# A change to a kernel

A Trainium2 kernel in raw Bass. Each change is traced through the code before it is run; then its result is given, and at the end why.

## The inputs

From the reference program:

~~~python
kernel_name = 'mk_gnn_preln_d4_gnn_r8_1a58f6'
~~~

The reference program's inputs, by name, type and shape:

~~~text
x: float32 [1250, 512]
src: int32 [40000]
dst: int32 [40000]
edge_attr_20: float32 [40000, 20]
edge_attr_4: float32 [40000, 4]
edge_type_32: int32 [40000]
edge_weight: float32 [40000]
edge_weight1: float32 [40000, 1]
L0_gnn_bases: float32 [8, 512, 512]
L0_gnn_w_comp: float32 [32, 8]
L0_gnn_h_bias: float32 [512]
L1_gnn_W1: float32 [512, 512]
L1_gnn_b1: float32 [512]
L1_gnn_W2: float32 [512, 512]
L1_gnn_b2: float32 [512]
L2_gnn_w_in2f_s: float32 [128, 32]
L2_gnn_w_in2f_v: float32 [128, 32]
L2_gnn_W1: float32 [20, 32]
L2_gnn_b1: float32 [32]
L2_gnn_W2: float32 [32, 192]
L2_gnn_b2: float32 [192]
L2_gnn_w_f2o1_s: float32 [64, 128]
L2_gnn_w_f2o1_v: float32 [64, 128]
L2_gnn_w_f2o2_s: float32 [128, 128]
L2_gnn_w_f2o2_v: float32 [128, 128]
L3_gnn_label: int32 [1]
L3_gnn_W1_l: float32 [512, 512]
L3_gnn_W1_r: float32 [512, 512]
L3_gnn_b1: float32 [512]
L3_gnn_W2_l: float32 [512, 512]
L3_gnn_W2_r: float32 [512, 512]
L3_gnn_b2: float32 [512]
~~~

## The kernel

This version passes the check below. Parts that the changes do not touch are left out, as marked.

~~~python
import concourse.bass as bass
from concourse import mybir
from contextlib import ExitStack
P = 128
NODES, FEAT, EDGES = 1250, 512, 40000
BLOCKS = -(-NODES // P)
LAST = NODES - (BLOCKS - 1) * P
HALF = BLOCKS // 2
KIN = FEAT // P
CHUNKS = 320
REAL_CHUNKS = -(-EDGES // P)
TAIL = EDGES - (REAL_CHUNKS - 1) * P
BASES, RELS = 8, 32
WIN = 12
WINDOWS = -(-NODES // WIN)
DSTP = WINDOWS * WIN + 4
AWIN = WIN * BLOCKS
HOTW = max(P, AWIN)
SPREAD = BASES * WIN
FULL_QUADS = REAL_CHUNKS // 4
REST = REAL_CHUNKS - 4 * FULL_QUADS
RING = 8
# ... lines 23 to 28 stand in the diff
SLOTS = RADIALS * QUAD * QUAD * P
ROW = 32
ZROW = 128
FILLS = 21
YCOL, RCUT, DSTC, SRCC = 20, 24, 25, 26
# ... lines 34 to 63 left out
def graph_layers(nc, src, dst, dst_next, etype, norm, attr, x, bases, w_comp, h_bias, g_w1, g_b1, g_w2, g_b2,
                 m_ws, m_wv, m_w1, m_b1, m_w2, m_b2, m_os, m_ov, m_qs, m_qv,
                 s_w1l, s_w1r, s_b1, s_w2l, s_w2r, s_b2, out):
# ... lines 67 to 75 left out
    with ctx:
        def sb(scope, name, shape, dt):
            return scope.enter_context(nc.sbuf_tensor(name, shape, dt))
        def sem(name):
            return ctx.enter_context(nc.semaphore(name))
# ... lines 81 to 85 left out
        src_i = sb(ctx, "src_i", [P, CHUNKS], i32)
# ... lines 87 to 95 left out
        idx_s = sb(ctx, "idx_s", [P, 2, QUAD * QUAD], i32)
# ... lines 97 to 108 left out
        turn = sb(ctx, "turn", [P, 2], f32)
# ... lines 110 to 114 left out
        coef = sb(coef_scope, "coef", [P, CHUNKS, BASES], f32)
# ... lines 116 to 118 left out
        idx = sb(part, "idx", [P, 2, 2 * RING], i32)
        hit = sb(part, "hit", [P, 2, QUAD, WIN], f32)
# ... lines 121 to 127 left out
        spread = sb(shared, "spread", [P, 2, QUAD, BASES, WIN], f32)
# ... lines 129 to 133 left out
        wc_blk = sb(part, "wc_blk", [P, QUAD * BASES], f32)
        wc_part = sb(part, "wc_part", [P, 3, QUAD * BASES], bf16)
# ... lines 136 to 153 left out
        att = sb(part, "att", [P, 2, QUAD, ROW], f32)
        part.close()
        z_scope.close()
# ... lines 157 to 162 stand in the diff
        x_low = [z[:, 2, 0:KIN, m * P:(m + 1) * P] for m in range(HALF)]
        x_add = [z[:, 1, 0:KIN, m * P:(m + 1) * P] for m in range(HALF)]
# ... lines 165 to 186 left out
        py = sb(late, "py", [P, 2, QUAD, 2 * HID], f32)
# ... lines 188 to 195 left out
        wa = sb(late, "wa", [P, KIN, FEAT], f32)
        seg_i = sb(late, "seg_i", [1, PLACES], i32)
        wb = sb(late, "wb", [P, KIN, FEAT], f32)
# ... lines 199 to 205 left out
        at = sb(late, "at", [P, 2, QUAD, QUAD, ROW], f32)
# ... lines 207 to 231 left out
        ps_all = ctx.enter_context(nc.psum_tensor("ps", [P, 8, 512], f32))
        ps = [ps_all[:, i, :] for i in range(8)]
        acc = ps_all[:, 3:8, :].rearrange("p i n -> p (i n)")
        def semaphores(names):
            return [sem(n) for n in names.split()]
        ld_tab, ld_wc, ld_bias, st_h, st_zero, ld_w12, st_u, ld_mp, ld_mq, ld_x1 = semaphores(
            "ld_tab ld_wc ld_bias st_h st_zero ld_w12 st_u ld_mp ld_mq ld_x1")
        ld_x = semaphores("ld_xp0 ld_xp1 ld_xp2 ld_xp3 ld_xp4")
        ld_et, ld_norm, row_ok, sel_ok, et_ok, et_pe, wc_ok, wc_up, wc_low = semaphores(
# ... lines 241 to 247 stand in the diff
        u_in = [sem(f"u_in{i}") for i in range(RING)]
        const, zero_ok, cnt_in, hit_ok, g_o, ga_o, z_zero, z_zero_a, et_hot, win_out, win_pe, cnt_pe, coef_pe, coef_ok, fit_ok = semaphores(
            "const zero_ok cnt_in hit_ok g_o ga_o z_zero z_zero_a et_hot win_out win_pe cnt_pe coef_pe coef_ok fit_ok")
# ... lines 251 to 261 stand in the diff
            "adj_act adj_ok deg_pe deg_ok deg_sq dis_ok bias_ok low_ok")
        h_row, tr_pe, ht_ok, lin_pe, hi_ok, agg_pe, pr_pe, out_ok = semaphores(
            "h_row tr_pe ht_ok lin_pe hi_ok agg_pe pr_pe out_ok")
        u_pe, u_ev, t_pe, t_act, h_pe, h_act, h_ok, w_pe, y_ok, p_ok, v_ok, m_ok, m_pe, agg_ok, pre_ok = semaphores(
            "u_pe u_ev t_pe t_act h_pe h_act h_ok w_pe y_ok p_ok v_ok m_ok m_pe agg_ok pre_ok")
# ... lines 267 to 273 stand in the diff
        def ht_of(q):
            return q if q < BLOCKS else q + TURNED
        OCT = 2 * QUAD
        OCTS = REAL_CHUNKS // OCT
# ... lines 278 to 280 left out
        TILES = BASES * KIN
# ... lines 282 to 284 left out
        assert JOINS[1] + TILES == EARLY and LOWER == EARLY + TILES and REAL_CHUNKS == OCTS * OCT + 1
# ... lines 286 to 292 left out
        def counted(i):
            return max(0, min(REAL_CHUNKS, (i + 1 - COUNT_FROM) * REAL_CHUNKS // COUNTED))
# ... lines 295 to 297 left out
            return len([1 for t, n in ORDERED if t <= s]) - EARLY_N - 1
        LOW_OCT, LOW_APART = counted(tile_end(LOWER + 6)) // OCT + 1, 5
# ... lines 300 to 306 stand in the diff
            with eng.Fori(first, n - last) as i:
                body(i)
            for i in range(n - last, n):
                body(i)
# ... lines 311 to 323 left out
        def loaded(r, rpar):
# ... lines 325 to 329 left out
        def in_reg(eng, value):
            return value if isinstance(value, int) else eng.to_reg(value)
        def after(eng, s, value):
            if not isinstance(value, int) or value > 0:
                eng.wait_ge(s, value)
        block = ctx.enter_context(nc.Block())
        @block.sync
        def _(sp):
            sp.dma_start(dst_i[:, :], dst).then_inc(ld_tab, 16)
            sp.dma_start(src_i[:, :], src).then_inc(ld_tab, 16)
            sp.dma_start(next_i, dst_next).then_inc(ld_next, 16)
# ... lines 341 to 347 left out
            for q in range(QUAD):
                sp.dma_start(wc_blk[RELS * q:RELS * (q + 1), BASES * q:BASES * (q + 1)], w_comp).then_inc(ld_wc, 16)
# ... lines 350 to 353 left out
            for i in range(FILLS):
# ... lines 355 to 358 left out
                sp.dma_start(slots[i * SLOTS // FILLS:(i + 1) * SLOTS // FILLS, :].rearrange(
                                 "(p a r) c -> p a (r c)", p=P, r=ZROW // ROW),
# ... lines 361 to 377 stand in the diff
                sp.dma_start(w1_blk[HID * c:HID * c + RAD, h], m_w1).then_inc(ld_mp, 16)
                sp.dma_start(w2_blk[h, P * c:P * (c + 1)], m_w2).then_inc(ld_mp, 16)
                sp.dma_start(b1_c[h, :], m_b1).then_inc(ld_mp, 16)
            sp.dma_start(b2_f[:, 0, :], m_b2.to_broadcast([3, P])).then_inc(ld_mp, 16)
            def sorted_quad(qn, par):
# ... lines 383 to 386 left out
                sp.dma_start(at[:, par, :, :, :].rearrange("p s c w -> p (s c w)"),
                             slots[bass.ds(qn * QUAD * QUAD * P, QUAD * QUAD * P), :].rearrange(
# ... lines 389 to 392 left out
            sp.dma_start(os_t[0:2 * HID, :], m_os).then_inc(ld_mq, 16)
            for i in range(2):
                sp.dma_start(ov_t[2 * HID * i:2 * HID * (i + 1), :], m_ov).then_inc(ld_mq, 16)
            sp.dma_start(qs_t, m_qs).then_inc(ld_mq, 16)
            sp.dma_start(qv_t, m_qv).then_inc(ld_mq, 16)
            sp.wait_ge(out_ok, AGG[2])
            for t, w in ((wa, s_w1l), (wb, s_w1r)):
                sp.dma_start(t[:, :, :], w.rearrange("(k p) f -> p k f", p=P)).then_inc(ld_w3, 16)
            sp.dma_start(b_a[:, 0:KIN], s_b1).then_inc(ld_w3, 16)
            sp.dma_start(b_b[:, :], s_b2.to_broadcast([P, FEAT])).then_inc(ld_w3, 16)
            def sorted_pair(i):
                for par in range(2):
                    sorted_quad(2 * i + par, par)
# ... lines 406 to 414 stand in the diff
            for par in range(2):
                sp.wait_ge(st_o[par], 16 * BLOCKS // 2)
        @block.scalar
        def _(act):
# ... lines 419 to 426 left out
            def row_slot(q, n):
                after(act, tr_pe, q - RING_H + 1)
# ... lines 429 to 439 left out
            def spread_by_node(lap, banks):
                act.wait_ge(node_pe, lap + 1)
# ... lines 442 to 445 left out
            def turned(lap, to, function):
                for i in range(TURNED):
                    k, (a, b) = i % KIN, GROUPS[i // KIN]
                    act.wait_ge(out_ok, AGG[lap] + i + 1)
# ... lines 450 to 453 left out
            clear(zk[3][:, BLOCKS * FEAT:BASES * DSTP], BASES * DSTP - BLOCKS * FEAT)
            clear(zk[2][:, 0:BASES * DSTP // 2], BASES * DSTP // 2)
# ... lines 456 to 475 left out
            def take_block(m):
                if m < HALF - 1:
                    act.wait_ge(half_pe, m + 1)
# ... lines 479 to 482 left out
            def source_pair(p):
                if p >= PAIRS:
                    act.wait_ge(a_pe, 2 * (p - PAIRS) + 2)
# ... lines 486 to 500 left out
            act.wait_ge(edges_done, 1)
# ... lines 502 to 505 left out
            for t in range(EARLY + KIN, UPPER):
                base_tile(t)
                if t == JOINS[2] + TILES - 1 + KIN:
                    take_block(2)
                    for k in range(2):
                        act.dma_start(w1_t[k], g_w1[k * P:(k + 1) * P, :]).then_inc(ld_w1, 16)
# ... lines 512 to 518 left out
                if t == LOWER + KIN + 2:
                    m = BLOCKS - 1
                    act.dma_start(x_high[m - HALF][0:LAST, :], x[m * P:m * P + LAST, :]).then_inc(ld_xh, 16)
                    for k in range(2, KIN):
                        act.dma_start(w1_t[k], g_w1[k * P:(k + 1) * P, :]).then_inc(ld_w1, 16)
                while pairs <= REAL_CHUNKS // 2 and 2 * (pairs - PAIRS) + 2 <= counted(tile_end(t - KIN + 1) - 1):
                    source_pair(pairs)
                    pairs += 1
            assert pairs == REAL_CHUNKS // 2 + 1
# ... lines 528 to 533 left out
            for i in range(BLOCKS + 4):
# ... lines 535 to 547 left out
                if i >= 4:
                    n = UPPER_FIRST[i - 4]
                    if i == 4:
                        act.wait_ge(deg_ok, 1)
                        nc.scalar.activation(dis[:, :], deg[:, :], ACT.Sqrt, bias=1.0).then_inc(deg_sq, 1)
# ... lines 553 to 561 stand in the diff
            act.wait_ge(ld_w12, 48)
            turned(0, ht, ACT.Relu)
            for n in range(BLOCKS):
# ... lines 565 to 580 left out
            def radial(st, r, par, s8):
# ... lines 582 to 586 left out
                if more(r + 1) and s8 % QUAD == 3:
                    half = (s8 // QUAD + 1) % 2 * QUAD
                    act.wait_ge(near_pe, 2 * (r + 1) + 2)
                    after(act, m_ok, st - 3)
                    nc.scalar.activation(u[:, half:half + QUAD, 0, :], ps[2].rearrange("p (s f) -> p s f", f=P), ACT.Copy)\
                        .then_inc(near_ev, 1)
                if valid(st + 1):
# ... lines 594 to 596 left out
                    after(act, m_ok, st)
# ... lines 598 to 602 left out
                if more(r + 1) and s8 % QUAD == 0:
                    act.wait_ge(t_pe, r + 2)
                    after(act, h_pe, r + 1)
# ... lines 606 to 621 left out
            act.wait_ge(ld_mq, 16 * 5)
# ... lines 623 to 667 left out
            act.wait_ge(ld_w3, 64)
# ... lines 669 to 672 left out
        def _(pool):
# ... lines 674 to 694 left out
            def copy_indices(at_chunk, par):
                nc.gpsimd.tensor_copy(idx[:, par, :], src_i[:, bass.ds(at_chunk, 2 * RING)]).then_inc(idx_ok, 1)
            def gather_lap(i, par, first, chunks=2 * RING):
                at_chunk = i * 4 * RING + par * 2 * RING
                indexed = in_reg(pool, i * 2 + par + 1)
                for c in range(chunks):
                    used = in_reg(pool, at_chunk + c - RING + 1)
                    pool.wait_ge(fit_ok, 1)
                    if not first or c >= RING:
                        pool.wait_ge(z_pe, used)
                    if c == 0:
                        pool.wait_ge(idx_ok, indexed)
                    if c == RING and chunks == 2 * RING:
                        copy_indices(at_chunk + 2 * RING, 1 - par)
                    nc.gpsimd.indirect_dma_start(
                        out=gath[:, c % RING, :], out_offset=None, in_=h_rows,
                        in_offset=bass.IndirectOffsetOnAxis(ap=idx[:, par, c:c + 1], axis=0))\
                        .then_inc(gathered[c % RING], 16)
            def rest_of_program(skip):
                pool.wait_ge(rank_ok, 1)
                pool.wait_ge(st_zero, 16 * FILLS)
                def copy_slots(chunk, turn_of):
                    nc.gpsimd.tensor_copy(idx_s[:, turn_of, :], slot_i[:, bass.ds(chunk, QUAD * QUAD)]).then_inc(att_ok, 1)
                def scatter_lap(i, turn_of, chunks=2 * OCT):
                    copied = in_reg(pool, i + 1)
# ... lines 720 to 736 stand in the diff
                    for turn_of in range(2):
                        scatter_lap(i * 2 + turn_of, turn_of)
# ... lines 739 to 746 stand in the diff
                               allow_small_or_imprecise_dtypes=True)
                nc.gpsimd.memset(w1_blk[:, :], 0.0)
                nc.gpsimd.memset(w2_blk[:, :], 0.0).then_inc(cnt_zero, 1)
                pool.wait_ge(st_u, 16 * BLOCKS)
                def gather_dst(st, par, s8):
                    if not valid(st):
                        return
                    there, used = in_reg(pool, lap16(st, s8)), in_reg(pool, st - RING + 1)
                    pool.wait_ge(st_u, 16 * BLOCKS)
                    pool.wait_ge(ld_at[s8 // QUAD], there)
                    after(pool, m_ok, used)
                    if s8 % QUAD == 1 and not (isinstance(st, int) and st < QUAD):
                        last = (s8 - 2) % RING
                        pool.wait_ge(u_in[last], in_reg(pool, lap_u(st - 2, last, QUAD - skip)))
                        pool.sem_inc(at_free, 1)
                    at_i = at[:, s8 // QUAD, s8 % QUAD, :, :].bitcast(i32)
                    for c in range(skip, QUAD):
                        nc.gpsimd.indirect_dma_start(
                            out=u[:, s8, c + 1 - skip, :], out_offset=None, in_=u_rows,
                            in_offset=bass.IndirectOffsetOnAxis(ap=at_i[:, c, DSTC:DSTC + 1], axis=0))\
# ... lines 767 to 774 left out
            with pool.If(pool.value_load(fits[0:1, 0:1], min_val=0, max_val=1) == 1):
# ... lines 776 to 782 left out
                gather_lap(LAPS, 1, False, REAL_CHUNKS - LAPS * 4 * RING - 2 * RING)
                rest_of_program(1)
            with pool.Else():
# ... lines 786 to 799 stand in the diff
            mm = nc.tensor.matmul
            pe.wait_ge(const, 2)
# ... lines 802 to 814 left out
            for i in range(2 * SLICES):
# ... lines 816 to 822 left out
                for g in range(half * ETS // 2, (half + 1) * ETS // 2):
                    for w in range(3):
                        last = mm(ps[j % 3][:, g * QUAD * BASES:(g + 1) * QUAD * BASES],
# ... lines 826 to 832 left out
            def add_edges(bank, h_slot, s_of):
                for k in range(KIN):
                    last = mm(bank[:, k * SPREAD:(k + 1) * SPREAD], gath[:, h_slot, k * P:(k + 1) * P],
                              s_of.rearrange("p b d -> p (b d)"), start=True, stop=True)
                return last
            def edge_chunk(c):
                if c % QUAD == 0:
                    pe.wait_ge(spread_ok, c // QUAD + 1)
                pe.wait_ge(gathered[c % RING], 16 * (c // RING) + 16)
                if c >= QUAD:
                    pe.wait_ge(z_add, c - QUAD + 2)
                add_edges(ps[c % QUAD], c % RING, spread[:, c // QUAD % 2, c % QUAD, :, :]).then_inc(z_pe, 1)
# ... lines 845 to 854 left out
            def base_product(i, in_order):
# ... lines 856 to 858 left out
                if t == JOINS[n]:
                    if in_order and n < HALF - 2:
                        pe.wait_ge(z_add, DONE_BY[n] + 1)
                    elif in_order and n == 3:
                        pe.wait_ge(z_add, REAL_CHUNKS)
                    elif not in_order or n >= HALF:
                        pe.wait_ge(edges_done, 1)
# ... lines 866 to 870 left out
                elif t == JOINS[n] + TILES - 1:
                    last.then_inc(half_pe, 1)
            with pe.If(fit == 1):
                for c in range(REAL_CHUNKS):
# ... lines 875 to 880 left out
                for i in range(due(REAL_CHUNKS - 1), EARLY_N):
                    base_product(i, True)
# ... lines 883 to 891 stand in the diff
                    pe.wait_ge(h_row, q + 1)
                    after(pe, ht_ok, ht_of(q) - 1)
# ... lines 894 to 898 left out
                def product(p, turned, n, w, ht=ht):
                    r = rows(n)
                    pe.wait_ge(ht_ok, turned)
                    after(pe, split_ok, p - 1)
                    for k in range(KIN):
                        last = mm(ps[6 + p % 2][0:r, :], ht[:, k, n * P:n * P + r], w[k], start=(k == 0), stop=(k == KIN - 1))
                    last.then_inc(lin_pe, 1)
                def aggregate(lap, n, bank, order=range(BLOCKS)):
                    r = rows(n)
                    for i, s in enumerate(order):
                        if n == 0:
                            if lap == 0:
                                pe.wait_ge(adj_ok, i + 1)
                            pe.wait_ge(split_ok, lap * BLOCKS + (UPPER_FIRST.index(s) if lap == 0 else i) + 1)
# ... lines 913 to 916 left out
                def aggregate_turned(lap, i, bank, order=range(BLOCKS)):
                    k, (a, b) = i % KIN, GROUPS[i // KIN]
                    for j, s in enumerate(order):
                        if i == 0:
                            if lap == 0:
                                pe.wait_ge(adj_ok, j + 1)
                            pe.wait_ge(split_ok, lap * BLOCKS + (UPPER_FIRST.index(s) if lap == 0 else j) + 1)
# ... lines 924 to 927 left out
                def by_node_rows(column, banks):
                    for n in range(BLOCKS):
                        r, a = rows(n), n % 4 * P
                        last = mm(ps[banks[n // 4]][:, a:a + r], column[0:r, n:n + 1].broadcast_to([r, P]), ident[0:r, 0:r],
                                  start=True, stop=True)
                    last.then_inc(node_pe, 1)
                def group_done(layer, n):
                    return HT[layer] + KIN * ([n * P < b for a, b in GROUPS].index(True) + 1)
                def weight(t):
                    return [t[:, k, :] for k in range(KIN)]
                for i in range(BLOCKS + 1):
# ... lines 939 to 942 left out
                    if i == 1:
                        pe.wait_ge(ld_w1, 16 * KIN)
                    if i == 2:
                        pe.wait_ge(deg_ok, 1)
                    if i:
                        product(i - 1, i, UPPER_FIRST[i - 1], w1_t)
# ... lines 949 to 952 left out
                for i in range(TURNED):
                    if i == 1:
                        pe.wait_ge(node_ok, 1)
                    after(pe, out_ok, i - 3)
# ... lines 957 to 963 stand in the diff
                    if n == 0:
                        pe.wait_ge(split_ok, 2 * BLOCKS)
                    after(pe, u_ev, n - 1)
# ... lines 967 to 970 left out
                for n in range(BLOCKS + 2):
                    if n < BLOCKS:
                        after(pe, out_ok, AGG[1] + n - 3)
                        aggregate(1, n, ps[(3 + TURNED + n) % 4])
                    if n == 2:
                        pe.wait_ge(ld_mu, 32)
# ... lines 977 to 984 left out
                def message(st, r, par, s8):
                    if more(r + 1) and s8 % QUAD == 2:
                        pe.wait_ge(y_ok, r + 2)
                        pe.wait_ge(act_o, 3 * (r + 1) + 1)
                        for q in range(QUAD):
                            last = mm(ps[2][:, q * P:(q + 1) * P], dst_b[:, q, :].broadcast_to([P, P]), ident_b[:, :],
# ... lines 991 to 999 left out
                    if valid(st + 1):
                        rn, rpar = (r + (s8 + 1) // QUAD - s8 // QUAD, (s8 + 1) // QUAD % 2)
                        pe.wait_ge(h_ok, rn + 1)
                        after(pe, m_ok, st)
                        q = (s8 + 1) % QUAD
                        mm(ps[1 - par][:, :], ones_b[:, :], b2_r[:, :].unsqueeze(1).broadcast_to([P, QUAD, P]),
# ... lines 1006 to 1008 left out
                    if more(r + 1) and s8 % QUAD == 0:
                        rpar = (s8 // QUAD + 1) % 2
                        pe.wait_ge(ld_at[rpar], loaded(r + 1, rpar))
# ... lines 1012 to 1043 left out
                pe.wait_ge(ld_mq, 16 * 5)
                pe.wait_ge(agg_ok, HALF)
                pe.wait_ge(q_x, 1)
                for n in range(-2, BLOCKS + 3):
                    if n + 2 < BLOCKS:
                        m = n + 2
                        r = rows(m)
                        after(pe, q_ev, m)
# ... lines 1052 to 1055 left out
                    if 0 <= n + 1 < BLOCKS:
# ... lines 1057 to 1059 left out
                        after(pe, q_act, m)
# ... lines 1061 to 1066 left out
                    if 0 <= n < BLOCKS:
                        r = rows(n)
                        pe.wait_ge(q_ok, n + 1)
                        after(pe, q_x, n + 1)
# ... lines 1071 to 1077 left out
                    if n == 3:
                        pe.wait_ge(ld_w3, 64)
                    if 0 <= n - 3 < BLOCKS:
                        product(2 * BLOCKS + n - 3, HT[3] + n - 2, n - 3, weight(wa))
# ... lines 1082 to 1084 left out
                for i in range(TURNED):
# ... lines 1086 to 1088 left out
                    after(pe, out_ok, AGG[2] + i - 1)
                    aggregate_turned(2, i, ps[i % 2])
                    for c in range(KIN):
# ... lines 1092 to 1101 stand in the diff
                    aggregate(3, n, ps[n % 2])
                    for k in range(KIN):
                        last = mm(ps[2 + n % 2][0:r, :], ht2[:, k, n * P:n * P + r], wb[:, k, :],
                                  start=(k == 0), stop=(k == KIN - 1))
                    last.then_inc(pr_pe, 1)
            def count(t):
                pe.wait_ge(hot_ok, t + 1)
# ... lines 1109 to 1112 left out
                if t >= 2:
                    pe.wait_ge(a_add, t)
                mm(ps[5 + t % 2 * 2][:, 0:AWIN], hot_s[:, t // 2 % PAIRS, t % 2, :], hot_d[:, t % QUAD, 0:AWIN], start=True, stop=True)\
                    .then_inc(a_pe, 1)
            def degrees():
                pe.wait_ge(cnt_done, 4)
# ... lines 1119 to 1123 left out
            def base_products(in_order, between):
# ... lines 1125 to 1127 left out
                for j in LAST_ORDER:
# ... lines 1129 to 1134 left out
                    last.then_inc(half_pe, 1)
# ... lines 1136 to 1141 left out
            with pe.Else():
                pe.sem_inc(a_pe, REAL_CHUNKS)
                for k in range(BLOCKS):
                    rank(k)
                for i in range(EARLY_N):
# ... lines 1147 to 1153 stand in the diff
        @block.vector
        def _(dve):
            v = nc.vector
# ... lines 1157 to 1193 left out
            v.tensor_scalar(win_f, dst_i[0:1, :], 0.0, float(DSTP - WIN), ALU.max, ALU.min).then_inc(win_out, 1)
            v.tensor_scalar(win_i[0:1, :], dst_i[0:1, :], 0.0, float(DSTP - WIN), ALU.max, ALU.min)
            v.tensor_scalar(tmp_i, src_i[:, :], P - 1, None, ALU.bitwise_and).then_inc(dve_o, n_v.up())
# ... lines 1197 to 1199 left out
            v.tensor_scalar(tmp_i, src_i[:, :], 7, None, ALU.logical_shift_right).then_inc(dve_o, n_v.up())
# ... lines 1201 to 1209 left out
            dve.wait_ge(ld_next, 16)
# ... lines 1211 to 1292 left out
            def make_spread(g, par):
                dve.wait_ge(hit_ok, g + 1)
                v.tensor_tensor(spread[:, par, :, :, :],
                                hit[:, par, :, :].unsqueeze(2).broadcast_to([P, QUAD, BASES, WIN]),
                                coef[:, bass.ds(g * QUAD, QUAD), :].unsqueeze(3).broadcast_to([P, QUAD, BASES, WIN]),
                                ALU.mult).then_inc(spread_ok, 1)
            def add_chunk(t, bank, w):
                dve.wait_ge(z_pe, t + 1)
                dve.wait_ge(z_add, t + 1)
                zw = z[:, :, :, bass.ds(w, WIN)]
                v.tensor_tensor(zw, zw, bank[:, 0:KIN * SPREAD].rearrange("p (k b d) -> p k b d", k=KIN, b=BASES), ALU.add)\
                    .then_inc(z_add, 1)
            def add_quad(g, par, further, chunks=QUAD, beside_chunk=None):
                w = load4(win_i[0:1, bass.ds(g * QUAD, QUAD)], DSTP - WIN)
                for q in range(chunks):
                    if q == 3 and further:
                        dve.wait_ge(z_pe, g * QUAD + QUAD)
# ... lines 1310 to 1316 left out
            def rank_begin(i):
                if i == 0:
                    v.memset(start_k[:, 0:1], -float(OFFSET))
                    v.tensor_scalar(blk_i, src_i[:, :], 7, None, ALU.logical_shift_right).then_inc(dve_o, n_v.up())
# ... lines 1321 to 1416 left out
            with dve.If(fit == 1):
                v.memset(turn[:, 0:1], 0.0).then_inc(z_add, 1)
# ... lines 1419 to 1426 left out
                add_quad(FULL_QUADS - 1, 1, False)
                add_quad(FULL_QUADS, 0, False, REST)
# ... lines 1429 to 1435 stand in the diff
                        dve.wait_ge(g_o, c * (1 + 2 * WINDOWS) + k * 2 + 1)
                        v.tensor_scalar(hit[:, 0, 0, :], iota_w[:, 0:WIN], one_off[:, 0:1], None, ALU.is_equal).then_inc(g_o, 1)
                        dve.wait_ge(g_o, c * (1 + 2 * WINDOWS) + k * 2 + 2)
                        v.tensor_scalar(one_off[:, 0:1], one_off[:, 0:1], -float(WIN), None, ALU.add).then_inc(g_o, 1)
# ... lines 1440 to 1452 stand in the diff
            v.memset(cnt_f[:, CLEARED:], 0.0).then_inc(dve_o, n_v.up())
            def make_hot(t, slot):
                v.tensor_scalar(hot_d[:, slot, 0:AWIN], iota_a[:, 0:AWIN], acol[:, bass.ds(t, 1)], None, ALU.is_equal)\
                    .then_inc(hot_ok, 1)
            def count_oct(g, further=OCT, chunks=OCT):
                w = load4(win_i[0:1, bass.ds(g * OCT, OCT)], DSTP - WIN)
                for q in range(chunks):
                    t = g * OCT + q
                    dve.wait_ge(a_pe, t + 1)
                    dve.wait_ge(a_add, t + 1)
                    cw = cnt[:, :, bass.ds(w[q], WIN)]
                    v.tensor_tensor(cw, cw, ps[5 + q % 2 * 2][:, 0:AWIN].rearrange("p (d s) -> p s d", s=BLOCKS), ALU.add)\
                        .then_inc(a_add, 1)
                    if q < further:
                        make_hot(t + QUAD, q % QUAD)
                    low, apart = divmod(t - LOW_OCT * OCT, LOW_APART)
# ... lines 1469 to 1484 left out
            def sum_blocks():
                dve.wait_ge(tile_pe, UPPER - KIN)
                v.tensor_tensor(cnt_sum[:, :, :], cnt[:, 0:HALF, 0:NODES], cnt[:, HALF:BLOCKS, 0:NODES], ALU.add).then_inc(cnt_done, 1)
                dve.wait_ge(cnt_done, 1)
                v.tensor_tensor(cnt_sum[:, 0:2, :], cnt_sum[:, 0:2, :], cnt_sum[:, 2:4, :], ALU.add).then_inc(cnt_done, 1)
                dve.wait_ge(cnt_done, 2)
                v.tensor_tensor(cnt_sum[:, 0, :], cnt_sum[:, 0, :], cnt_sum[:, 1, :], ALU.add).then_inc(cnt_done, 1)
                dve.wait_ge(cnt_done, 3)
                for i, (a, b) in enumerate(((0, HALF * P), (HALF * P, NODES))):
                    last = v.tensor_tensor(deg_part[i], cnt_sum[:, 0, a:b], cnt_sum[:, 4, a:b], ALU.add)
                last.then_inc(cnt_done, 1)
            shared_waits = n_v.n
            def layers(graph, near):
                n_v.n = shared_waits
                def lower_part(p, n, scale=None):
# ... lines 1500 to 1502 left out
                    if scale is None:
                        v.tensor_tensor(hl[0:r, n, :], bank, up, ALU.subtract).then_inc(split_ok, 1)
                    else:
                        v.scalar_tensor_tensor(hl[0:r, n, :], bank, scale, up, ALU.mult, ALU.subtract).then_inc(split_ok, 1)
# ... lines 1507 to 1519 left out
                def taken(n):
                    r = rows(n)
                    if n >= HALF:
                        dve.wait_ge(half_pe, HALF + UPPER_FIRST.index(n))
# ... lines 1524 to 1559 left out
                dve.wait_ge(ld_w12, 48)
# ... lines 1561 to 1671 left out
                def message(st, r, par, s8):
# ... lines 1673 to 1680 left out
                    if more(r + 1) and s8 % QUAD == 0:
                        dve.wait_ge(ld_at[rpar], loaded(r + 1, rpar))
# ... lines 1683 to 1696 left out
                dve.wait_ge(ld_mq, 16 * 5)
# ... lines 1698 to 1724 left out
                dve.wait_ge(ld_w3, 64)
                add_bias(3 * BLOCKS)
                dve.wait_ge(node_ok, 2)
                for i in range(TURNED):
                    a, b = GROUPS[i // KIN]
                    dve.wait_ge(agg_pe, AGG[2] + i + 1)
                    after(dve, ht_ok, HT[4] + i - 1 if i >= 2 else 0)
# ... lines 1732 to 1740 left out
                for n in range(BLOCKS):
                    r = rows(n)
                    dve.wait_ge(agg_pe, AGG[3] + n + 1)
                    after(dve, st_o[n % 2], 16 * (n // 2))
# ... lines 1745 to 1750 left out
            with dve.If(fit == 1):
# ... lines 1752 to 1756 left out
                v.memset(turn[:, 1:2], 0.0).then_inc(a_add, 1)
# ... lines 1758 to 1761 left out
                dve.wait_ge(a_add, REAL_CHUNKS + 1)
                sum_blocks()
                layers(adj, True)
            with dve.Else():
# ... lines 1766 to 1772 stand in the diff
                    v.tensor_scalar(one_off[:, 1:2], dst_i[:, bass.ds(c, 1)], float(BLOCKS), None, ALU.mult)\
                        .then_inc(ga_o, 1)
                    dve.wait_ge(ga_o, c * (2 + WINDOWS) + 1)
                    v.tensor_tensor(one_off[:, 0:1], one_off[:, 1:2], sized_i[:, 0:1], ALU.add).then_inc(ga_o, 1)
# ... lines 1777 to 1790 stand in the diff
                sum_blocks()
                layers(adj_any, False)
def kernel(x, src, dst, edge_attr_20, edge_attr_4, edge_type_32, edge_weight, edge_weight1, L0_gnn_bases, L0_gnn_w_comp,
# ... lines 1794 to 1806 left out
    words = [np.asarray(edge_attr_20), np.asarray(edge_attr_4), np.asarray(edge_weight).reshape(EDGES, 1),
             np.asarray(dst, np.int32).reshape(EDGES, 1).view(f32), np.asarray(src, np.int32).reshape(EDGES, 1).view(f32),
             np.zeros((EDGES, ROW - SRCC - 1), f32)]
    arrays = dict(
        src=by_chunks(src)[:, :, 0], dst=by_chunks(dst, PADDST)[:, :, 0], etype=etype,
        dst_next=by_chunks(np.append(np.asarray(dst)[1:], np.asarray(dst)[-1:]), PADDST)[:, :, 0],
        norm=by_chunks(edge_weight1)[:, :, 0], attr=by_chunks(np.concatenate(words, axis=1)), x=x,
        bases=L0_gnn_bases, w_comp=L0_gnn_w_comp, h_bias=np.asarray(L0_gnn_h_bias).reshape(1, FEAT),
        g_w1=L1_gnn_W1, g_b1=np.asarray(L1_gnn_b1).reshape(KIN, P).T, g_w2=L1_gnn_W2,
# ... lines 1816 to 1821 left out
        s_w2l=np.asarray(L3_gnn_W2_l).T, s_w2r=np.asarray(L3_gnn_W2_r).T, s_b2=np.asarray(L3_gnn_b2).reshape(1, FEAT))
# ... lines 1823 to 1832 left out
~~~

## The check

Each version is built for the chip and then run in the instruction-level simulator with its race detector on. The run must end, and the outputs must be finite and agree with the reference within bounds. A version can fail by a data race, a semaphore race, a deadlock, NaN or inf, wrong values, a read of memory that it has not written, or a refusal by the build. The simulator fills memory that was never written with NaN and refuses most reads of bytes that still belong to an earlier tile. The race detector takes semaphore waits and drains, with what follows from them, as order. Queue order serves between TensorE's matmuls and transposes, except in the row-tile case below; on another engine it does not order a compute instruction's write after an earlier compute instruction's read, whatever the distance. It also counts as data races, when nothing orders them, two engines on one PSUM bank and 32-partition quadrant, reads included; two matmuls from different row tiles of one tiling mode into one bank and quadrant; and two Pool instructions in which different Q7 cores both read or both write the same 16 partitions, the cores being counted from each operand's start partition. A wait on an engine's compute instruction covers its earlier compute instructions. Most reads of SBUF or PSUM bytes last written under another tensor's name are refused, padding included.

## Change 1, to the kernel above

~~~diff
--- before.py
+++ after.py
@@ -23,6 +23,7 @@
 QUAD = 4
 PAIRS = 3
 LAPS = REAL_CHUNKS // (4 * RING)
+ATTS = 4
 STEPS = 81
 PLACES = STEPS * QUAD
 RADIALS = -(-STEPS // QUAD)
@@ -157,6 +158,7 @@
         cnt_f = cnt[:, :, :].rearrange("p s d -> p (s d)").bitcast(f32)
         sort_t = base_t[:, :, :].rearrange("p k f -> p (k f)")
         zero_t = att[:, 0, :, :].rearrange("p c w -> p (c w)")
+        att_of = [att[:, 0, :, :], att[:, 1, :, :]] + [z[:, 3, b, 0:QUAD * ROW].rearrange("p (c w) -> p c w", c=QUAD) for b in (6, 7)]
         src_neg = src_i[:, :].bitcast(f32)
         run_sum, place, blk_f, slot_f, blk_i, in_blk = (sort_t[:, CHUNKS * i:CHUNKS * (i + 1)] for i in range(6))
         blk_i, in_blk = blk_i.bitcast(i32), in_blk[:, 0:CHUNKS // 2].bitcast(bf16)
@@ -241,7 +243,7 @@
             "ld_et ld_norm row_ok sel_ok et_ok et_pe wc_ok wc_up wc_low")
         ld_base = semaphores("ld_base0 ld_base1 ld_base2 ld_base3")
         ld_xl, ld_xz, ld_xh, st_x = semaphores("ld_xl ld_xz ld_xh st_x")
-        ld_att, st_att = semaphores("ld_att0 ld_att1"), semaphores("st_att0 st_att1")
+        ld_att, st_att = semaphores("ld_att0 ld_att1 ld_att2 ld_att3"), semaphores("st_att0 st_att1 st_att2 st_att3")
         ld_at = semaphores("ld_at0 ld_at1")
         st_o = semaphores("st_o0 st_o1")
         gathered = [sem(f"gathered{i}") for i in range(RING)]
@@ -251,11 +253,10 @@
         src_ok, hot_abs, hot_src = semaphores("src_ok hot_abs hot_src")
         ln_stat, ln_std, ln_rs, ln_h = semaphores("ln_stat ln_std ln_rs ln_h")
         idx_ok, spread_ok, z_pe, z_add = semaphores("idx_ok spread_ok z_pe z_add")
-        g_idx, g_gath, g_spread, g_pe, g_add, edges_done = semaphores(
-            "g_idx g_gath g_spread g_pe g_add edges_done")
+        edges_done = sem("edges_done")
         in_ok, rank_pe, rank_ok, cnt_zero = semaphores("in_ok rank_pe rank_ok cnt_zero")
-        hot_ok, a_pe, a_add, ga_hot, ga_pe, ga_add, cnt_done = semaphores(
-            "hot_ok a_pe a_add ga_hot ga_pe ga_add cnt_done")
+        hot_ok, a_pe, a_add, ga_pe, cnt_done = semaphores(
+            "hot_ok a_pe a_add ga_pe cnt_done")
         tile_pe, half_pe, o_free, o_done, att_ok = semaphores(
             "tile_pe half_pe o_free o_done att_ok")
         adj_act, adj_ok, deg_pe, deg_ok, deg_sq, dis_ok, bias_ok, low_ok = semaphores(
@@ -267,7 +268,7 @@
         q_t, q_ev, q_o, q_act, q_ok, q_pe, q_x = semaphores("q_t q_ev q_o q_act q_ok q_pe q_x")
         dve_o, act_o = semaphores("dve_o act_o")
         at_free, near_pe, near_ev, node_pe, node_ok = semaphores("at_free near_pe near_ev node_pe node_ok")
-        ld_w1, ld_mu, ld_w3, ld_w4, ld_w5, ld_next, split_ok = semaphores("ld_w1 ld_mu ld_w3 ld_w4 ld_w5 ld_next split_ok")
+        ld_w1, ld_mu, ld_w3, ld_next, split_ok = semaphores("ld_w1 ld_mu ld_w3 ld_next split_ok")
         TURN = (5, 4)
         HT = [0, BLOCKS, BLOCKS + TURNED, 2 * BLOCKS + TURNED, 3 * BLOCKS + TURNED, 3 * BLOCKS + 2 * TURNED]
         AGG = [0, TURNED, TURNED + BLOCKS, 2 * TURNED + BLOCKS, 2 * TURNED + 2 * BLOCKS]
@@ -300,7 +301,7 @@
         assert LOW_OCT * OCT + 3 * HALF * LOW_APART < REAL_CHUNKS - 2 * OCT
         assert all(due(DONE_BY[n]) <= ORDERED.index((JOINS[n], n)) for n in range(HALF - 2))
         REAL_QUADS = -(-REAL_CHUNKS // QUAD)
-        ATT_DONE = [16 * len([t for t in range(REAL_CHUNKS) if t // QUAD % 2 == par]) for par in range(2)]
+        ATT_DONE = [16 * len([t for t in range(REAL_CHUNKS) if t // QUAD % ATTS == slot]) for slot in range(ATTS)]
         def steps(eng, n, first, last, body, skip=0):
             for i in range(skip, first):
                 body(i)
@@ -361,17 +362,19 @@
                              zero_t.unsqueeze(1).broadcast_to([P, SLOTS * ROW // P // FILLS // ZROW, ZROW]))\
                     .then_inc(st_zero, 16)
             sp.wait_ge(st_zero, 16 * FILLS)
-            def attributes(g, par, lap):
-                after(sp, st_att[par], 16 * QUAD * lap)
-                sp.dma_start(att[:, par, :, :], attr[:, bass.ds(g * QUAD, QUAD), :]).then_inc(ld_att[par], 16)
-            def attribute_pair(i):
-                for par in range(2):
-                    attributes(2 * i + par, par, i)
-            steps(sp, REAL_QUADS // 2, 1, 0, attribute_pair)
-            attributes(REAL_QUADS - 1, (REAL_QUADS - 1) % 2, REAL_QUADS // 2)
+            sp.wait_ge(half_pe, 1)
+            def attributes(g, slot, lap):
+                after(sp, st_att[slot], 16 * QUAD * lap)
+                sp.dma_start(att_of[slot], attr[:, bass.ds(g * QUAD, QUAD), :]).then_inc(ld_att[slot], 16)
+            def attribute_lap(i):
+                for slot in range(ATTS):
+                    attributes(ATTS * i + slot, slot, i)
+            steps(sp, REAL_QUADS // ATTS, 1, 0, attribute_lap)
+            for g in range(REAL_QUADS // ATTS * ATTS, REAL_QUADS):
+                attributes(g, g % ATTS, g // ATTS)
             sp.wait_ge(adj_ok, BLOCKS)
-            for par in range(2):
-                sp.wait_ge(st_att[par], ATT_DONE[par])
+            for slot in range(ATTS):
+                sp.wait_ge(st_att[slot], ATT_DONE[slot])
             sp.wait_ge(cnt_zero, 2)
             for c in range(QUAD):
                 h = slice(HID * c, HID * (c + 1))
@@ -406,9 +409,9 @@
             steps(sp, RADIALS // 2, 1, 0, sorted_pair, skip=1)
             sorted_quad(RADIALS - 1, 0)
             sp.wait_ge(lin_pe, 3 * BLOCKS)
-            sp.dma_start(wa[:, :, :], s_w2l.rearrange("(k p) f -> p k f", p=P)).then_inc(ld_w4, 16)
+            sp.dma_start(wa[:, :, :], s_w2l.rearrange("(k p) f -> p k f", p=P)).then_inc(ld_w3, 16)
             sp.wait_ge(pr_pe, TURNED)
-            sp.dma_start(wb[:, :, :], s_w2r.rearrange("(k p) f -> p k f", p=P)).then_inc(ld_w5, 16)
+            sp.dma_start(wb[:, :, :], s_w2r.rearrange("(k p) f -> p k f", p=P)).then_inc(ld_mq, 16)
             for n in range(BLOCKS):
                 sp.wait_ge(out_ok, AGG[3] + n + 1)
                 sp.dma_start(out[n * P:n * P + rows(n), :], low[0:rows(n), n % 2, :]).then_inc(st_o[n % 2], 16)
@@ -553,9 +556,9 @@
                         act.wait_ge(dis_ok, 1)
                     upper_part(i - 4, n, dis[0:rows(n), n:n + 1])
                     if i == 4:
-                        act.dma_start(wb[:, :, :], g_w2.rearrange("(k p) f -> p k f", p=P)).then_inc(ld_w12, 16)
                         act.dma_start(b_a[:, 0:KIN], g_b1).then_inc(ld_w12, 16)
                         act.dma_start(b_b[:, :], g_b2.to_broadcast([P, FEAT])).then_inc(ld_w12, 16)
+            act.dma_start(wa[:, :, :], g_w2.rearrange("(k p) f -> p k f", p=P)).then_inc(ld_w12, 16)
             act.wait_ge(adj_ok, BLOCKS)
             act.dma_start(ws_t[:, :], m_ws).then_inc(ld_mu, 16)
             act.dma_start(wv_t[:, :], m_wv).then_inc(ld_mu, 16)
@@ -720,17 +723,17 @@
                     pool.wait_ge(st_zero, 16 * FILLS)
                     pool.wait_ge(att_ok, copied)
                     for c in range(chunks):
-                        par, r = c // QUAD % 2, P if chunks == 2 * OCT or c < chunks - 1 else TAIL
+                        slot, r = c // QUAD, P if chunks == 2 * OCT or c < chunks - 1 else TAIL
                         if c % QUAD == 0:
-                            loaded = in_reg(pool, i * 32 + c // OCT * 16 + 16)
+                            loaded = in_reg(pool, i * 16 + 16)
                             pool.wait_ge(rank_ok, 1)
-                            pool.wait_ge(ld_att[par], loaded)
+                            pool.wait_ge(ld_att[slot], loaded)
                         if c == OCT and chunks == 2 * OCT:
                             copy_slots((i + 1) * 2 * OCT, 1 - turn_of)
                         nc.gpsimd.indirect_dma_start(
                             out=slots, out_offset=bass.IndirectOffsetOnAxis(
                                 ap=idx_s[0:r, turn_of, c:c + 1], axis=0),
-                            in_=att[0:r, par, c % QUAD, :], in_offset=None).then_inc(st_att[par], 16)
+                            in_=att_of[slot][0:r, c % QUAD, :], in_offset=None).then_inc(st_att[slot], 16)
                 laps = REAL_CHUNKS // (2 * OCT)
                 copy_slots(0, 0)
                 with pool.Fori(0, laps // 2) as i:
@@ -739,8 +742,8 @@
                 scatter_lap(laps - 1, 0)
                 scatter_lap(laps, 1, REAL_CHUNKS - laps * 2 * OCT)
                 pool.wait_ge(adj_ok, BLOCKS)
-                for par in range(2):
-                    pool.wait_ge(st_att[par], ATT_DONE[par])
+                for slot in range(ATTS):
+                    pool.wait_ge(st_att[slot], ATT_DONE[slot])
                 nc.gpsimd.iota(row_neg[:, :], pattern=[[0, 1]], base=0, channel_multiplier=-1,
                                allow_small_or_imprecise_dtypes=True)
                 nc.gpsimd.iota(iota_h[:, :], pattern=[[1, P]], base=0, channel_multiplier=0,
@@ -786,14 +789,14 @@
                 with pool.Fori(0, REAL_CHUNKS) as c:
                     used = in_reg(pool, c * WINDOWS + 1)
                     pool.wait_ge(fit_ok, 1)
-                    pool.wait_ge(g_add, used)
-                    nc.gpsimd.tensor_copy(idx[:, 0, 0:1], src_i[:, bass.ds(c, 1)]).then_inc(g_idx, 1)
+                    pool.wait_ge(z_add, used)
+                    nc.gpsimd.tensor_copy(idx[:, 0, 0:1], src_i[:, bass.ds(c, 1)]).then_inc(idx_ok, 1)
                     indexed = in_reg(pool, c + 1)
                     pool.wait_ge(fit_ok, 1)
-                    pool.wait_ge(g_idx, indexed)
+                    pool.wait_ge(idx_ok, indexed)
                     nc.gpsimd.indirect_dma_start(
                         out=gath[:, 0, :], out_offset=None, in_=h_rows,
-                        in_offset=bass.IndirectOffsetOnAxis(ap=idx[:, 0, 0:1], axis=0)).then_inc(g_gath, 16)
+                        in_offset=bass.IndirectOffsetOnAxis(ap=idx[:, 0, 0:1], axis=0)).then_inc(gathered[0], 16)
                 rest_of_program(0)
         @block.tensor
         def _(pe):
@@ -883,9 +886,9 @@
             with pe.Else():
                 with pe.Fori(0, REAL_CHUNKS) as c:
                     with pe.Fori(0, WINDOWS) as k:
-                        pe.wait_ge(g_gath, c * 16 + 16)
-                        pe.wait_ge(g_spread, c * WINDOWS + k + 1)
-                        add_edges(ps[0], 0, spread[:, 0, 0, :, :]).then_inc(g_pe, 1)
+                        pe.wait_ge(gathered[0], c * 16 + 16)
+                        pe.wait_ge(spread_ok, c * WINDOWS + k + 1)
+                        add_edges(ps[0], 0, spread[:, 0, 0, :, :]).then_inc(z_pe, 1)
             def layers(upper, lower, graph, near):
                 def transpose_rows(q, n, vectors=False):
                     r = rows(n)
@@ -957,7 +960,7 @@
                     aggregate_turned(0, i, ps[(3 + i) % 4], ADJ_ORDER)
                 pe.wait_ge(ld_w12, 48)
                 for n in range(BLOCKS):
-                    product(BLOCKS + n, group_done(1, n), n, weight(wb))
+                    product(BLOCKS + n, group_done(1, n), n, weight(wa))
                 def u_product(n):
                     r = rows(n)
                     pe.wait_ge(ht_ok, HT[2] + n + 1)
@@ -1092,10 +1095,10 @@
                         last = mm(ps[2 + i % 2][:, 0:b - a], wb[:, c, k * P:(k + 1) * P], ht[:, c, a:b],
                                   start=(c == 0), stop=(c == KIN - 1))
                     last.then_inc(pr_pe, 1)
-                pe.wait_ge(ld_w4, 16)
+                pe.wait_ge(ld_w3, 16 * 5)
                 for n in range(BLOCKS):
                     product(3 * BLOCKS + n, group_done(4, n), n, weight(wa), ht2)
-                pe.wait_ge(ld_w5, 16)
+                pe.wait_ge(ld_mq, 16 * 6)
                 for n in range(BLOCKS):
                     r = rows(n)
                     after(pe, out_ok, AGG[3] + n - 1)
@@ -1147,7 +1150,7 @@
                     base_product(i, False)
                 with pe.Fori(0, REAL_CHUNKS) as c:
                     with pe.Fori(0, WINDOWS) as k:
-                        pe.wait_ge(ga_hot, c * WINDOWS + k + 1)
+                        pe.wait_ge(hot_ok, c * WINDOWS + k + 1)
                         mm(ps[5][:, 0:AWIN], hot_d[:, 1, 0:P], hot_d[:, 0, 0:AWIN], start=True, stop=True).then_inc(ga_pe, 1)
                 base_products(False, lambda i: None)
                 layers(hs[:, :, :].bitcast(f32), hl[:, :, :].bitcast(f32), adj_any, False)
@@ -1429,7 +1432,7 @@
                 dve.wait_ge(z_add, REAL_CHUNKS + 1)
                 v.memset(one_off[:, 1:2], 0.0).then_inc(edges_done, 1)
             with dve.Else():
-                v.memset(turn[:, 0:1], 0.0).then_inc(g_add, 1)
+                v.memset(turn[:, 0:1], 0.0).then_inc(z_add, 1)
                 with dve.Fori(0, REAL_CHUNKS) as c:
                     v.tensor_scalar(one_off[:, 0:1], dst_i[:, bass.ds(c, 1)], 0.0, None, ALU.add).then_inc(g_o, 1)
                     with dve.Fori(0, WINDOWS) as k:
@@ -1440,13 +1443,13 @@
                         v.tensor_tensor(spread[:, 0, 0, :, :],
                                         hit[:, 0, 0, :].unsqueeze(1).broadcast_to([P, BASES, WIN]),
                                         coef[:, bass.ds(c, 1), :].rearrange("p t b -> p (t b)").unsqueeze(2)
-                                        .broadcast_to([P, BASES, WIN]), ALU.mult).then_inc(g_spread, 1)
-                        dve.wait_ge(g_pe, c * WINDOWS + k + 1)
-                        dve.wait_ge(g_add, c * WINDOWS + k + 1)
+                                        .broadcast_to([P, BASES, WIN]), ALU.mult).then_inc(spread_ok, 1)
+                        dve.wait_ge(z_pe, c * WINDOWS + k + 1)
+                        dve.wait_ge(z_add, c * WINDOWS + k + 1)
                         zw = z[:, :, :, bass.ds(k * WIN, WIN)]
                         v.tensor_tensor(zw, zw, ps[0][:, 0:KIN * SPREAD].rearrange("p (k b d) -> p k b d", k=KIN, b=BASES), ALU.add)\
-                            .then_inc(g_add, 1)
-                dve.wait_ge(g_add, REAL_CHUNKS * WINDOWS + 1)
+                            .then_inc(z_add, 1)
+                dve.wait_ge(z_add, REAL_CHUNKS * WINDOWS + 1)
                 v.memset(one_off[:, 1:2], 0.0).then_inc(edges_done, 1)
                 n_v.n = at_edges
                 all_ranks()
@@ -1766,7 +1769,7 @@
                 dve.sem_inc(src_ok, 1)
                 dve.wait_ge(cnt_zero, 1)
                 dve.wait_ge(dve_o, shared_waits)
-                v.memset(turn[:, 1:2], 0.0).then_inc(ga_add, 1)
+                v.memset(turn[:, 1:2], 0.0).then_inc(a_add, 1)
                 with dve.Fori(0, REAL_CHUNKS) as c:
                     v.tensor_scalar(hot_d[:, 1, 0:P], iota_a[:, 0:P], srclo[:, bass.ds(c, 1)], None, ALU.is_equal)
                     v.tensor_scalar(sized_i[:, 0:1], src_i[:, bass.ds(c, 1)], 7, None, ALU.logical_shift_right)
@@ -1777,14 +1780,14 @@
                     with dve.Fori(0, WINDOWS) as k:
                         dve.wait_ge(ga_o, c * (2 + WINDOWS) + k + 2)
                         v.tensor_scalar(hot_d[:, 0, 0:AWIN], iota_a[:, 0:AWIN], one_off[:, 0:1], None, ALU.is_equal)\
-                            .then_inc(ga_hot, 1)
+                            .then_inc(hot_ok, 1)
                         dve.wait_ge(ga_pe, c * WINDOWS + k + 1)
                         v.tensor_scalar(one_off[:, 0:1], one_off[:, 0:1], -float(AWIN), None, ALU.add).then_inc(ga_o, 1)
-                        dve.wait_ge(ga_add, c * WINDOWS + k + 1)
+                        dve.wait_ge(a_add, c * WINDOWS + k + 1)
                         cw = cnt[:, :, bass.ds(k * WIN, WIN)]
                         v.tensor_tensor(cw, cw, ps[5][:, 0:AWIN].rearrange("p (d s) -> p s d", s=BLOCKS), ALU.add)\
-                            .then_inc(ga_add, 1)
-                dve.wait_ge(ga_add, REAL_CHUNKS * WINDOWS + 1)
+                            .then_inc(a_add, 1)
+                dve.wait_ge(a_add, REAL_CHUNKS * WINDOWS + 1)
                 for m in range(HALF):
                     for step in range(3):
                         take_low(m, step)
~~~

### Trace

1. The hunks in order.
- `ATTS = 4` is added.
- `att_of` is two `att` halves plus `z[:, 3, 6, 0:128]` and `z[:, 3, 7, 0:128]`.
- `ld_att` and `st_att` grow to four semaphores each.
- Nine semaphores (`g_idx g_gath g_spread g_pe g_add ga_hot ga_add ld_w4 ld_w5`) are dropped.
- `ATT_DONE` is counted modulo 4.
- On sync: a new wait on `half_pe`, attribute laps of four, and four end waits. `s_w2l` now raises `ld_w3`, and `s_w2r` raises `ld_mq`.
- On scalar: `g_w2` goes to `wa` instead of `wb`, and is issued after the loop.
- On Pool: the scatter indexes slots. The fallback uses `z_add`, `idx_ok` and `gathered[0]`.
- On tensor: fallback names change, the second linear reads `weight(wa)`, and there are new waits `ld_w3` 80 and `ld_mq` 96.
- On vector: fallback names change.

2. Load and scatter counts. REAL_CHUNKS = ceil(40000/128) = 313 and REAL_QUADS = 79. `steps(sp, 19, 1, 0, ...)` issues quads 0 to 75, then 76, 77, 78 go to slots 0, 1, 2 with lap 19. On Pool, laps = 313 // 16 = 19. The Fori covers laps 0 to 17, then `scatter_lap(18, 0)`, then lap 19 with 9 chunks. For c = 0..15, `c // QUAD` gives slots 0..3; for c = 0..8 it gives 0, 0, 0, 0, 1, 1, 1, 1, 2.
- First lap: `loaded` = 16, one load per slot.
- Lap 10: 176, eleven loads.
- Lap 19: 320, twenty loads of slots 0 to 2.
All of these match.

3. Reuse of a slot. Four scatters of +16 per lap make 64, and the reload waits `16 * QUAD * lap`: 64 at lap 1, 640 at lap 10, 1216 at lap 19. Each wait needs every scatter of the earlier laps, so no load overwrites a slot still being read. ATT_DONE: slots 0 and 1 hold 80 chunks (1280), slot 2 holds 77 (1232), slot 3 holds 76 (1216). The sums 80+80+77+76 = 313 agree. Only one load per slot is in flight, so the semaphore rule of the Trainium skill (DMA page: one semaphore per in-flight slot) is kept.

4. Are the two z pieces free when loaded? z is KIN by BASES by DSTP per partition, with DSTP = 105*12+4 = 1264. Columns 0:128 belong to node block 0. The passing code overwrites such columns in `x_low = [z[:, 2, 0:KIN, m * P:(m + 1) * P] ...]`, and `take_block` waits `half_pe, m + 1` for this. `half_pe` 1 is raised by `last.then_inc(half_pe, 1)` at `JOINS[0] + TILES - 1`, the end of block 0's 32 tiles. Sync now has `sp.wait_ge(half_pe, 1)` before the first load. TensorE waited `z_add` up to `DONE_BY[0] + 1`, so the VectorE adds into block 0 also precede it, and through them the clears. This access is ordered.

5. Other users of those bytes under the name z. `x_low` is k = 2 and `x_add` is k = 1, each over bases 0 to 3. The new pieces are k = 3, bases 6 and 7, so they do not meet. Later blocks read columns from 128 up. The bytes scattered were last written by the DMA under z, so no foreign name is read. The view "p (c w) -> p c w" with c = 4, w = 32 matches the [P, 4, 32] source.

6. Late tensors over z. `z_scope.close()` comes before `late`, so some late tensor lies on these bytes. Byte offsets inside z are 30*5056 = 151680 and 31*5056 = 156736, 512 bytes each, a span of 5568, which can lie inside one 8192-byte weight tensor. The move of `g_w2` from `wb` to `wa` fits `wb` being that tensor. `wb` is now first written by sync after `out_ok, AGG[2]`, later on the same engine than the four `st_att` waits, so that write is ordered. The exact addresses are in left-out lines.

7. Is `wa` free when scalar writes it? The DMA follows ten `upper_part` calls, which by the counts follow `product` and hence all base products on TensorE; MATMULs complete in order. Whether some other reader shares `wa`'s bytes, an `att` half for instance, is not shown. The later `s_w1l` write into `wa` waits `out_ok, AGG[2]`, which follows the second layer's aggregates and so its products from `wa`. Ordered.

8. `ld_w12` still totals 48. Could moving the third DMA behind the loop close a cycle? Scalar's and TensorE's waits for 48 come after that first layer. VectorE's `dve.wait_ge(ld_w12, 48)` stands after left-out lines 1524 to 1559. The lower parts feeding `split_ok` have to run in the first layer, and the bias loaded with it serves the next, so no cycle shows.

9. Does the new sync wait on `half_pe` stall something needed first? Pool enters `rest_of_program` only after its last gather, and the edge chain needs no attribute load. The sync DMAs behind it serve later layers, and those after the attribute loads wait `adj_ok` anyway. No cycle.

10. Shared semaphores. `ld_w3` has four DMAs, 64, then a fifth. The fifth follows `lin_pe` 30, whose products follow TensorE's `ld_w3` 64, so the first four have landed. The waits for 64 can be met only by them, and 80 needs all. `ld_mq`: os, two ov, qs, qv = 80. The sixth follows `pr_pe` TURNED, after TensorE's wait for 80. The wait for 96 is exact. No wait has two possible meeters.

11. Fallback names. `pool.If ... Else` and its partners run one branch, so merged semaphores are raised by one branch. Counts reach 313*105+1 = 32866 on `z_add` and `a_add`, the same totals as on the old names. With eight sorted windows of width 12 fitting, this branch should stay idle; whether the drawn input fits rests on the passing code's own test. Semaphores: four added, nine removed, five fewer than before.

12. Operands. The scatter source is SBUF with partitions in dim 0, and row ranges P or TAIL = 64 apply to the last chunk only, in slot 2. Legal.

13. Weighing. Counts, reuse and merged semaphores all close. The riskiest access is the attribute load into `z[:, 3, 6:8, 0:128]`, closed by `sp.wait_ge(half_pe, 1)`. What remains is the unseen placement of `wa` and `wb`, where a data race would be the likely failure. The forecast is a pass.

Verdict before the run: it passes the check (chance of passing: 73 in 100).

### Result

The version failed with a data race.

~~~text
RaceCondition: Single-core race (core 0)
WRITE(idx_s) without proper synchronization with prior op READ(idx_s) that updates st_att3 to 16, but this WRITE only waited on st_att3 >= 0.
Prior Instruction I-2878 :  PL DMACopy out=[dt.float32@slots_set:[[32, 43008], [1, 32]]] in=[dt.float32@z_set+39184:[[40448, 128], [1, 32]], dt.int32@idx_s_set+12:[[32, 128], [1, 1]], R[Pool_last_index_2876]] queue=qPoolDynamic mode=Copy oob_is_err=True cce_op=AluOpType.bypass single_packet=False ant_dge_precooked=False  update:S[st_att3]+=16
Current Instruction I-2926 :  PL TensorCopy out=[dt.int32@idx_s_set:[[32, 128], [1, 16]]] in=[dt.int32@slot_i_set:R[Pool_tmp_2933][[320, 128], [1, 16]]]  update:S[att_ok]++1
~~~

## Trying a fix

The prior read is a scatter from `z_set+39184`, slot 3, using `idx_s_set+12`: chunk 12 of a lap with `turn_of` 0. The current write is the next lap's `copy_slots(..., 1 - turn_of)`, which refills that half of `idx_s`. At `c == OCT`, chunk 8, Pool has waited for `ld_att` of slots 0, 1 and 2 only. Each such load waited `64 * lap` on its own `st_att`, so the previous lap's slot 3 scatters remain uncovered. The change to `slot = c // QUAD` set this off: with `par = c // QUAD % 2`, two loads covered chunks 12 to 15 already by chunk 4. The refill needs `ld_att[3]` first, which Pool already awaits at chunk 12. Moving the copy there needs no extra wait. The printed `copy_indices` refill does not use these semaphores.

~~~diff
--- before.py
+++ after.py
@@ -729,5 +729,5 @@
                             pool.wait_ge(rank_ok, 1)
                             pool.wait_ge(ld_att[slot], loaded)
-                        if c == OCT and chunks == 2 * OCT:
+                        if c == OCT + QUAD and chunks == 2 * OCT:
                             copy_slots((i + 1) * 2 * OCT, 1 - turn_of)
                         nc.gpsimd.indirect_dma_start(
~~~

At chunk 12 Pool has waited `16 * i + 16` on all four `ld_att`; those loads waited `64 * i` on their `st_att`, so every reader of the old `idx_s` half is finished. All nineteen full laps still reach the copy, so `att_ok` reaches 20 as before. No load depends on the copy of the same lap, so no cycle appears. The remaining risk is a later race over `wa`, `wb` or the z pieces, whose placement is not printed. Chance of passing: 84 in 100.

The patched version passed the check.

The run confirms that waiting for all four slots before the refill closes the race; the patched version was not run on a chip. It cures the fault, adding no wait. The refill starts four chunks later, giving up that lead before the next lap's `att_ok` wait. "two loads covered chunks 12 to 15" is wrong: the `ld_att[1]` load alone did; the `ld_att[0]` load covered 8 to 11.

## Why change 1 failed

The check's rule decides: semaphore waits and drains give order, and on Pool, queue order does not order a compute instruction's write after an earlier DMA's read. Before the change, lap 1 waited at c = 4 for `ld_att[1]` at 48, a load issued after `st_att[1]` reached 128. The Trainium skill's GPSIMD page says consecutive Pool instructions are no barrier between Q7 cores; at least eight scatters lie between here, so harm on a chip is unclear (not run).

The trace in hindsight. No step visited `if c == OCT and chunks == 2 * OCT:`, an unchanged line printed inside the scatter hunk. Step 2 ran that loop for `ld_att` counts only. Step 3 asked whether the attribute bytes could be reloaded and closed there, without asking what else the same waits had ordered.

Step 13's claim that "reuse" closes therefore holds for the attribute slots only, and its "What remains is the unseen placement of `wa` and `wb`" is false: the order of the `idx_s` copy was open too. The patched version passed with the lines that place and load `wa` and `wb` untouched.

Step 11's "eight sorted windows of width 12" rests on no printed line. Its guess that the fallback stays idle leaned on it, but the failure does not turn on it.

To carry over. When a ring of buffers is deepened, list every other buffer whose reuse was ordered through the ring's waits, and redo at its unchanged trigger point which slots have been waited for by then.
